# A change to a kernel

A Trainium2 kernel in raw Bass. Each change is traced through the code before it is run; then its result is given, and at the end why.

## The inputs

From the reference program:

~~~python
kernel_name = 'mk_metaformer_d1_conv_nchw128_r4_de9199'
_drawn_inputs = setup_inputs
def setup_inputs(seed: int=0):
    np.random.seed(seed)
    _w = jnp.asarray
    def _rec_inputs():
        import jax
        import jax.numpy as jnp
        _gk = jax.random.key(seed)
        x = -7.109e-05 + 0.9999 * jax.random.normal(jax.random.fold_in(_gk, 1), (8, 32, 64, 64), jnp.float32)
        return x
    x = _rec_inputs()
    def _L0_conv_setup():
        import jax, jax.numpy as jnp
        import numpy as np
        HEADS = 4
        DIM_HEAD = 32
        LN_EPS = 1e-05
        key = jax.random.key(seed)
        k1, k2, k3 = jax.random.split(key, 3)
        B, C, T, F = (8, 32, 64, 64)
        hidden = HEADS * DIM_HEAD
        x = jax.random.normal(k1, (B, C, T, F), dtype=jnp.float32)
        w_qkv = jax.random.normal(k2, (hidden * 3, C), dtype=jnp.float32) * (1.0 / np.sqrt(C))
        b_qkv = jnp.zeros((hidden * 3,), dtype=jnp.float32)
        w_out = jax.random.normal(k3, (C, hidden), dtype=jnp.float32) * (1.0 / np.sqrt(hidden))
        b_out = jnp.zeros((C,), dtype=jnp.float32)
        g_ln = jnp.ones((C,), dtype=jnp.float32)
        return {'x': x, 'w_qkv': w_qkv, 'b_qkv': b_qkv, 'w_out': w_out, 'b_out': b_out, 'g_ln': g_ln}
    _L0_conv_all = _L0_conv_setup()
    _L0_conv_in = {k: v for k, v in _L0_conv_all.items() if k in ('w_qkv', 'b_qkv', 'w_out', 'b_out', 'g_ln')}
    del _L0_conv_all
    def _L0_ffn_setup():
        import jax, jax.numpy as jnp
        import numpy as np
        B, N, D, C, E, K = (8, 2048, 32, 32, 8, 2)
        key = jax.random.key(seed)
        k0, k1, k2 = jax.random.split(key, 3)
        x = jax.random.normal(k0, (B, N, D), dtype=jnp.float32)
        router_w = jax.random.normal(k1, (D, E), dtype=jnp.float32) * 0.05
        router_b = jnp.zeros((E,), dtype=jnp.float32)
        expert_w = jax.random.normal(k2, (E, D, C), dtype=jnp.float32) * (1.0 / np.sqrt(D))
        expert_b = jnp.zeros((E, C), dtype=jnp.float32)
        return {'x': x, 'router_w': router_w, 'router_b': router_b, 'expert_w': expert_w, 'expert_b': expert_b}
    _L0_ffn_all = _L0_ffn_setup()
    _L0_ffn_in = {k: v for k, v in _L0_ffn_all.items() if k in ('router_w', 'router_b', 'expert_w', 'expert_b')}
    del _L0_ffn_all
    return {'x': x, 'L0_conv_w_qkv': _L0_conv_in['w_qkv'], 'L0_conv_b_qkv': _L0_conv_in['b_qkv'], 'L0_conv_w_out': _L0_conv_in['w_out'], 'L0_conv_b_out': _L0_conv_in['b_out'], 'L0_conv_g_ln': _L0_conv_in['g_ln'], 'L0_ffn_router_w': _L0_ffn_in['router_w'], 'L0_ffn_router_b': _L0_ffn_in['router_b'], 'L0_ffn_expert_w': _L0_ffn_in['expert_w'], 'L0_ffn_expert_b': _L0_ffn_in['expert_b']}
def setup_inputs(seed=0):
    import zlib
    import numpy as np
    out = dict(_drawn_inputs(seed))
    spreads = {'L0_conv_b_qkv': (0.0, 2.0),
     'L0_conv_b_out': (0.0, 0.1),
     'L0_conv_g_ln': (1.0, 0.2),
     'L0_ffn_router_b': (0.0, 0.1),
     'L0_ffn_expert_b': (0.0, 0.1)}
    factors = {'L0_conv_w_qkv': 8.0, 'L0_conv_w_out': 8.0}
    for name, (base, spread) in spreads.items():
        noise = np.random.default_rng([zlib.crc32(name.encode()), seed]).standard_normal(out[name].shape)
        drawn = base * np.exp(spread * noise) if base else spread * noise
        out[name] = jnp.asarray(drawn.astype(out[name].dtype))
    for name, factor in factors.items():
        out[name] = (out[name] * factor).astype(out[name].dtype)
    return out
~~~

## The kernel

This version passes the check below. Parts that the changes do not touch are left out, as marked.

~~~python
import concourse.bass as bass
from concourse import mybir
from contextlib import ExitStack
NB, C, N = 8, 32, 4096
HEADS, DH = 4, 32
CH = HEADS * DH
P = 128
G = N // P
J = P // C
T = G // J
E = 8
EPS = 1e-5
EPS_IN = 1e-6
SCALE = DH ** -0.5
QMAX, NORM, KMAX, GATE = 4, 8, 4, 8
QEXP, XT, STACK, KEXP, OUTU = 8, 2, 4, 8, 2
LAST = 26
STEPS = range(LAST)
AT_QEXP = (0, 1, 2, 3, 4, 5, 6, 7)
AT_ATTEND = (2, 3, 4, 5, 6, 7, 8, 9)
AT_HEADS = (3, 5, 7, 9)
AT_SQUARE2 = 10
AT_X2 = 13
AT_CENTER3 = 16
AT_SCALE3 = 21
AT_RSTD2 = (11, 12, 12, 13)
AT_MEAN3 = 15
AT_SQUARE3 = 18
AT_RSTD3 = (18, 19, 19, 20)
AT_SPLIT3 = 22
AT_STACK3 = (0, 1, 2, 3)
AT_ROUTER = 4
AT_ROUTE = (4, 5, 5, 6, 6, 7)
AT_RESIDUAL = 5
AT_E2 = 6
AT_GATES = 7
AT_EXPERTS = (8, 9, 10, 11, 12, 14, 15, 17)
AT_OUT = (9, 10, 11, 12, 13, 15, 16, 18)
AT_XT = (18, 19)
AT_MEAN1 = 20
AT_CENTER1 = 20
AT_SQUARE1 = 21
AT_RSTD1 = (22, 23, 23, 24)
AT_SCALE1 = 0
AT_SPLIT1 = 2
AT_STACK1 = (8, 9, 10, 11)
AT_KMAX = (9, 10, 11, 12)
AT_KROW = 13
AT_KROW_TURN = 14
AT_KROW_ADD = 15
AT_QMAX = (12, 13, 14, 15)
AT_QROWS_TURN = (15, 17)
AT_QROWS_COPY = (16, 18)
AT_KEXP = (16,17,18,19,20,20,21,21)
AT_SUMS = (17,18,19,20,21,22,22,23)
AT_CONTEXT = (23,24,25)
AT_CONTEXT_TURN = (24,25)
EKS = 4
GATEDS = 4
SETUP_V = 34
def build(nc, x, w_qkv, b_qkv, w_out, b_out, g_ln, router_w, router_b, expert_w, expert_b, out):
    f32, f16, u32, i32 = mybir.dt.float32, mybir.dt.float16, mybir.dt.uint32, mybir.dt.int32
    ALU, ACT, AX = mybir.AluOpType, mybir.ActivationFunctionType, mybir.AxisListType
    x_v = x.rearrange("b c (j t) f -> b j c (t f)", j=J)
    out_v = out.rearrange("b c (j t) f -> b j c (t f)", j=J)
    ctx = ExitStack()
    with ctx:
        def sb(name, shape, dt=f32):
            return ctx.enter_context(nc.sbuf_tensor(name, shape, dt))
        def sem(name):
            return ctx.enter_context(nc.semaphore(name))
        ident = sb("ident", [P, P])
        ident16 = sb("ident16", [P, P], f16)
        ones = sb("ones", [P, P])
        headmask = sb("headmask", [P, HEADS, C])
        ctxscale = sb("ctxscale", [P, HEADS, C])
        ctxbias = sb("ctxbias", [P, HEADS, C])
        bout_rep = sb("bout_rep", [P, C])
        bout_mean = sb("bout_mean", [P, 1])
        bout_centered = sb("bout_centered", [P, C])
        g_rep = sb("g_rep", [P, C])
        u_mean = sb("u_mean", [C + 1, HEADS])
        maxpick = sb("maxpick", [P, 16, CH], f16)
        rank = sb("rank", [P, G, E])
        row_high = sb("row_high", [P, 1])
        row_low = sb("row_low", [P, 1])
        w_nat = sb("w_nat", [P, 3, C])
        b_nat = sb("b_nat", [P, 3])
        qk_nat = sb("qk_nat", [P, 2, P])
        v_nat = sb("v_nat", [P, C + 1])
        wo_nat = sb("wo_nat", [C, P])
        wo_block = sb("wo_block", [P, HEADS, C])
        u_mat = sb("u_mat", [C + 1, P])
        NW = 2 * CH + E * C + E
        w_rows = sb("w_rows", [P, NW])
        w_high = sb("w_high", [P, NW], f16)
        w_low = sb("w_low", [P, NW], f16)
        w_stack = sb("w_stack", [P, NW], f16)
        groups = [(0, 2 * CH), (2 * CH, 2 * CH + E * C), (2 * CH + E * C, NW)]
        amax = sb("amax", [P, 3])
        gmax = sb("gmax", [3, 1])
        gpow = sb("gpow", [3, 1])
        gdiag = sb("gdiag", [3, 3])
        wscale = sb("wscale", [P, 3])
        winv = sb("winv", [P, 3])
        ws_q = w_stack[:, 0:CH]
        ws_k = w_stack[:, CH:2 * CH]
        ws_e = w_stack[:, 2 * CH:2 * CH + E * C]
        ws_r = w_stack[:, 2 * CH + E * C:NW]
        x_in = sb("x_in", [P, N // J])
        x_tok = sb("x_tok", [P, 2, G * C])
        LN = (1, 2, 3)
        centered = {k: sb(f"centered{k}", [P, G * C]) for k in LN}
        squares = {k: sb(f"squares{k}", [P, G * C]) for k in LN}
        nsum = {k: sb(f"nsum{k}", [P, G]) for k in LN}
        nmean = {k: sb(f"nmean{k}", [P, G]) for k in LN}
        vsum = {k: sb(f"vsum{k}", [P, G]) for k in LN}
        vari = {k: sb(f"vari{k}", [P, G]) for k in LN}
        root = {k: sb(f"root{k}", [P, G]) for k in LN}
        rr = {k: sb(f"rr{k}", [P, G]) for k in LN}
        ru = {k: sb(f"ru{k}", [P, G]) for k in LN}
        rstd = {k: sb(f"rstd{k}", [P, G]) for k in LN}
        xhat = sb("xhat", [P, G, C + 1])
        xhat3 = sb("xhat3", [P, G, C])
        parts = {k: sb(f"parts{k}", [P, G, P], f16) for k in (1, 3)}
        stack = {k: sb(f"stack{k}", [P, N], f16) for k in (1, 3)}
        kmax = sb("kmax", [P, KMAX])
        nkmax = sb("nkmax", [P, 1])
        kmax_nat = sb("kmax_nat", [P, P], f16)
        ws_kmax = sb("ws_kmax", [P, CH], f16)
        ek = sb("ek", [P, EKS, 4, CH])
        gnat = sb("gnat", [P, P])
        grec = sb("grec", [P, 1])
        gtr = sb("gtr", [C + 1, P])
        mix = sb("mix", [P, P])
        mixz = sb("mixz", [P, P + HEADS])
        nqmax = sb("nqmax", [P, 2, 16 * HEADS])
        qmax_nat = sb("qmax_nat", [P, 2, 2, 16 * HEADS], f16)
        qmax_tr = sb("qmax_tr", [P, 2, P], f16)
        eq = sb("eq", [P, EKS, 4 * P])
        zrec = sb("zrec", [P, 2, 4, HEADS])
        heads = sb("heads", [P, G, CH])
        pairs = sb("pairs", [P, G, 2 * C])
        scaled = sb("scaled", [P, G * C])
        gained = sb("gained", [P, G * C])
        x2 = sb("x2", [P, G * C])
        residual = sb("residual", [P, G * C])
        logit = sb("logit", [P, G, E])
        logit2 = sb("logit2", [P, G, E])
        tie1 = sb("tie1", [P, G, E])
        tie2 = sb("tie2", [P, G, E])
        one1 = sb("one1", [P, G, E])
        one2 = sb("one2", [P, G, E])
        gates = sb("gates", [P, G, E])
        top1 = sb("top1", [P, G])
        top2 = sb("top2", [P, G])
        pick1 = sb("pick1", [P, G])
        pick2 = sb("pick2", [P, G])
        gap = sb("gap", [P, G])
        e2 = sb("e2", [P, G])
        den = sb("den", [P, G])
        g1 = sb("g1", [P, G])
        g2 = sb("g2", [P, G])
        gated = sb("gated", [P, GATEDS, E, 4, C])
        y_out = sb("y_out", [P, N // J])
        wide = ctx.enter_context(nc.psum_tensor("wide", [P, 2, 1024], f32))
        narrow = ctx.enter_context(nc.psum_tensor("narrow", [P, 2, 512], f32))
        sums = ctx.enter_context(nc.psum_tensor("sums", [P, 512], f32))
        small = ctx.enter_context(nc.psum_tensor("small", [P, 512], f32))
        loaded = sem("weights_loaded")
        made = sem("constants_made")
        setup_v = sem("setup_vector_steps")
        setup_t = sem("setup_tensor_steps")
        x_loaded = sem("x_loaded")
        stored = sem("stored")
        wide_full, wide_free = sem("wide_full"), sem("wide_free")
        narrow_full, narrow_free = sem("narrow_full"), sem("narrow_free")
        small_full, small_free = sem("small_full"), sem("small_free")
        mean_ready = {k: sem(f"mean_ready{k}") for k in (1, 3)}
        center_ready = {k: sem(f"center_ready{k}") for k in LN}
        square_ready = {k: sem(f"square_ready{k}") for k in LN}
        rstd_ready = {k: sem(f"rstd_ready{k}") for k in LN}
        xhat_ready = {k: sem(f"xhat_ready{k}") for k in LN}
        high_ready = {k: sem(f"high_ready{k}") for k in (1, 3)}
        parts_ready = {k: sem(f"parts_ready{k}") for k in (1, 3)}
        kmax_nat_ready = sem("kmax_nat_ready")
        ek_used = sem("ek_used")
        mixz_ready = sem("mixz_ready")
        qmax_nat_ready = sem("qmax_nat_ready")
        x2_ready = sem("x2_ready")
        residual_ready = sem("residual_ready")
        gap_ready, e2_ready = sem("gap_ready"), sem("e2_ready")
        probs_ready, gates_ready = sem("probs_ready"), sem("gates_ready")
        gated_used = sem("gated_used")
        out_full = sem("out_full")
        y_ready = sem("y_ready")
        y_free = sem("y_free")
        ln1_v, kq_v = sem("layernorm1_vector_steps"), sem("key_query_vector_steps")
        norm_v = sem("normalise_vector_steps")
        ln23_v, route_v = sem("layernorm23_vector_steps"), sem("route_vector_steps")
        heads_p, ln2_p, gates_p = sem("heads_pool_steps"), sem("layernorm2_pool_steps"), sem("gates_pool_steps")
        LN1_V, KQ_V, LN23_V, ROUTE_V = 10, 5, 19, 14
        class Chain:
            def __init__(self, eng, s, base):
                self.eng, self.s, self.base, self.n = eng, s, base, 0
            def inc(self, ins):
                ins.then_inc(self.s, 1)
                self.n += 1
                return self
            def wait(self):
                self.eng.wait_ge(self.s, self.base + self.n)
        class Places:
            def __init__(self, i, cur, prev, nxt, ahead):
                if isinstance(i, int):
                    a, b, c, d = (min(max(i + k, 0), NB) for k in (2, 1, 0, -1))
                    self.w, self.n, self.s = 8 * b + 8 * c + 8 * d, 2 * a + 12 * b + 8 * c + 4 * d, 6 * b + d
                else:
                    self.w, self.n, self.s = 24 * i, 26 * i + 12, 7 * i + 5
                w = n = s = 0
                self.qexp, self.norm, self.gate, self.kmax, self.qmax = {}, {}, {}, {}, {}
                self.xt, self.kexp, self.stack = {}, {}, {1: {}, 3: {}}
                if prev:
                    self.logit, s = s, s + 1
                if nxt:
                    self.ktr, self.qtr, self.ctx, self.gtr, self.mix = s, s + 1, s + 3, s + 4, s + 5
                for step in STEPS:
                    for there, table, at in ((ahead, self.xt, AT_XT), (prev, self.stack[3], AT_STACK3),
                                             (cur, self.qexp, AT_QEXP), (nxt, self.stack[1], AT_STACK1),
                                             (nxt, self.kexp, AT_KEXP)):
                        for unit, its_step in enumerate(at):
                            if there and its_step == step:
                                table[unit], n = n, n + 1
                    for there, table, at in ((cur, self.norm, AT_ATTEND), (prev, self.gate, AT_EXPERTS),
                                             (nxt, self.kmax, AT_KMAX), (nxt, self.qmax, AT_QMAX)):
                        for unit, its_step in enumerate(at):
                            if there and its_step == step:
                                table[unit], w = w, w + 1
        def run(engine, iteration):
            iteration(-2, False, False, False, True)
            iteration(-1, False, False, True, True)
            iteration(0, True, False, True, True)
            with engine.Fori(1, NB - 2) as i:
                iteration(i, True, True, True, True)
            iteration(NB - 2, True, True, True, False)
            iteration(NB - 1, True, True, False, False)
            iteration(NB, False, True, False, False)
        def units(there, at, step):
            return [unit for unit, its_step in enumerate(at) if there and its_step == step]
        def wait_slot(eng, free, at, slots):
            if isinstance(at, int) and at < slots:
                return
            eng.wait_ge(free, at - slots + 1)
        block = ctx.enter_context(nc.Block())
        @block.sync
        def _(sp):
            def load(b):
                sp.dma_start(x_in[:, :], x_v[bass.ds(b, 1)].rearrange("b j c i -> (b j) c i")).then_inc(x_loaded, 16)
            load(0)
            sp.dma_start(w_nat[:, :, :], w_qkv.rearrange("(s p) c -> p s c", p=P)).then_inc(loaded, 16)
            sp.dma_start(b_nat[:, :], b_qkv.rearrange("(s p) -> p s", p=P),
                         allow_slow_non_contiguous=True).then_inc(loaded, 16)
            sp.dma_start(wo_nat[:, :], w_out).then_inc(loaded, 16)
            sp.dma_start(bout_rep[:, :], b_out.partition_broadcast(P)).then_inc(loaded, 16)
            sp.dma_start(g_rep[:, :], g_ln.partition_broadcast(P)).then_inc(loaded, 16)
            sp.wait_ge(made, 1)
            lo, hi = groups[1]
            for r in range(3):
                rows = slice(C * r, C * r + C)
                sp.dma_start(w_rows[rows, lo:hi].rearrange("d (e c) -> d e c", e=E),
                             expert_w.rearrange("e d c -> d e c")).then_inc(loaded, 16)
                sp.dma_start(w_rows[rows, hi:NW], router_w).then_inc(loaded, 16)
            for r in (96, 97):
                sp.dma_start(w_rows[r:r + 1, lo:hi],
                             expert_b.rearrange("e c -> (e c)").unsqueeze(0)).then_inc(loaded, 16)
                sp.dma_start(w_rows[r:r + 1, hi:NW], router_b.unsqueeze(0)).then_inc(loaded, 16)
            def store(b):
                sp.wait_ge(y_ready, OUTU * b + OUTU)
                sp.dma_start(out_v[bass.ds(b, 1)].rearrange("b j c i -> (b j) c i"), y_out[:, :]).then_inc(stored, 16)
                sp.wait_ge(stored, 16 * b + 16)
                sp.sem_inc(y_free, 1)
            def load_next(b):
                sp.wait_ge(mean_ready[1], b)
                load(b)
            sp.sem_inc(y_free, 1)
            load_next(1)
            load_next(2)
            with sp.Fori(1, NB - 2) as i:
                load_next(i + 2)
                store(i - 1)
            for b in range(NB - 3, NB):
                store(b)
        @block.gpsimd
        def _(pool):
            nc.gpsimd.memset(w_rows[:], 0.0).then_inc(made, 1)
            nc.gpsimd.memset(ones[:], 1.0).then_inc(made, 1)
            nc.gpsimd.memset(maxpick[:], 0.0).then_inc(made, 1)
            nc.gpsimd.memset(qk_nat[:], 0.0).then_inc(made, 1)
            nc.gpsimd.memset(kmax_nat[:], 0.0).then_inc(made, 1)
            nc.gpsimd.memset(gnat[:], 0.0).then_inc(made, 1)
            nc.gpsimd.memset(xhat[:, :, C:C + 1], 1.0).then_inc(made, 1)
            for k in (1, 3):
                nc.gpsimd.memset(parts[k][:, :, 96:P], 1.0).then_inc(made, 1)
            pool.wait_ge(made, 9)
            nc.gpsimd.affine_select(out=ident[:], in_=ones[:], pattern=[[-1, P]], compare_op=ALU.is_equal,
                                    fill=0.0, base=0, channel_multiplier=1).then_inc(made, 1)
            nc.gpsimd.affine_select(out=ident16[:], in_=ones[:], pattern=[[-1, P]], compare_op=ALU.is_equal,
                                    fill=0.0, base=0, channel_multiplier=1).then_inc(made, 1)
            nc.gpsimd.affine_select(out=headmask[:], in_=ones[:].rearrange("p (h c) -> p h c", h=HEADS),
                                    pattern=[[-DH, HEADS], [0, C]], compare_op=ALU.is_ge,
                                    fill=0.0, base=0, channel_multiplier=1).then_inc(made, 1)
            nc.gpsimd.affine_select(out=maxpick[:].rearrange("p t (h d) -> p t h d", h=HEADS),
                                    in_=maxpick[:].rearrange("p t (h d) -> p t h d", h=HEADS),
                                    pattern=[[-HEADS, 16], [-1, HEADS], [0, DH]], compare_op=ALU.not_equal,
                                    fill=1.0, base=0, channel_multiplier=1).then_inc(made, 1)
            nc.gpsimd.affine_select(out=row_high[:], in_=ones[:, 0:1], pattern=[[0, 1]], compare_op=ALU.is_ge,
                                    fill=0.0, base=63, channel_multiplier=-1).then_inc(made, 1)
            nc.gpsimd.affine_select(out=row_low[:], in_=ones[:, 0:1], pattern=[[0, 1]], compare_op=ALU.is_ge,
                                    fill=0.0, base=-64, channel_multiplier=1).then_inc(made, 1)
            pool.wait_ge(made, 15)
            nc.gpsimd.affine_select(out=headmask[:], in_=headmask[:], pattern=[[DH, HEADS], [0, C]],
                                    compare_op=ALU.is_ge, fill=0.0, base=DH - 1,
                                    channel_multiplier=-1).then_inc(made, 1)
            nc.gpsimd.affine_select(out=maxpick[:].rearrange("p t (h d) -> p t h d", h=HEADS),
                                    in_=maxpick[:].rearrange("p t (h d) -> p t h d", h=HEADS),
                                    pattern=[[-HEADS, 16], [-1, HEADS], [0, DH]], compare_op=ALU.not_equal,
                                    fill=1.0, base=-64, channel_multiplier=1).then_inc(made, 1)
            nc.gpsimd.affine_select(out=row_high[:], in_=row_high[:], pattern=[[0, 1]], compare_op=ALU.not_equal,
                                    fill=1.0, base=-96, channel_multiplier=1).then_inc(made, 1)
            nc.gpsimd.affine_select(out=row_low[:], in_=row_low[:], pattern=[[0, 1]], compare_op=ALU.is_ge,
                                    fill=0.0, base=95, channel_multiplier=-1).then_inc(made, 1)
            pool.wait_ge(made, 19)
            nc.gpsimd.affine_select(out=row_low[:], in_=row_low[:], pattern=[[0, 1]], compare_op=ALU.not_equal,
                                    fill=1.0, base=-97, channel_multiplier=1).then_inc(made, 1)
            nc.gpsimd.iota(rank[:], pattern=[[0, G], [-1, E]], base=E, channel_multiplier=0,
                           allow_small_or_imprecise_dtypes=True).then_inc(made, 1)
            def per_tile(stat):
                return stat[:].unsqueeze(2).broadcast_to([P, G, C])
            def tiles(flat):
                return flat.rearrange("p (g c) -> p g c", c=C)
            def center(k, src, b):
                pool.wait_ge(mean_ready[k], b + 1)
                nc.gpsimd.tensor_tensor(tiles(centered[k][:]), tiles(src), per_tile(nmean[k]),
                                        ALU.add).then_inc(center_ready[k], 1)
            def scale(k, dst, b):
                pool.wait_ge(rstd_ready[k], b + 1)
                return nc.gpsimd.tensor_tensor(dst, tiles(centered[k][:]), per_tile(rstd[k]), ALU.mult)
            def over_experts(stat):
                return stat[:].unsqueeze(2).broadcast_to([P, G, E])
            def make_gates(c, g):
                pool.wait_ge(probs_ready, g + 1)
                c.inc(nc.gpsimd.tensor_tensor(one1[:], one1[:], over_experts(g1), ALU.mult))
                c.inc(nc.gpsimd.tensor_tensor(one2[:], one2[:], over_experts(g2), ALU.mult))
                c.wait()
                nc.gpsimd.tensor_tensor(gates[:], one1[:], one2[:], ALU.add).then_inc(gates_ready, 1)
            def sum_heads(pos, c, f, q):
                pool.wait_ge(wide_free, pos.w + pos.norm[2 * q + 1] + 1)
                here = slice(8 * q, 8 * q + 8)
                c.inc(nc.gpsimd.tensor_tensor(pairs[:, here, :], heads[:, here, 0:2 * C], heads[:, here, 2 * C:4 * C],
                                              ALU.add))
                c.wait()
                c.inc(nc.gpsimd.tensor_tensor(tiles(centered[2][:])[:, here, :], pairs[:, here, 0:C],
                                              pairs[:, here, C:2 * C], ALU.add))
                c.wait()
                nc.gpsimd.tensor_tensor(tiles(gained[:])[:, here, :], tiles(centered[2][:])[:, here, :],
                                        g_rep[:].unsqueeze(1).broadcast_to([P, 8, C]),
                                        ALU.mult).then_inc(center_ready[2], 1)
# ... lines 367 to 394 left out
        def _(act):
            act.wait_ge(setup_v, SETUP_V)
            def square(k, b):
                act.wait_ge(center_ready[k], 4 * b + 4 if k == 2 else b + 1)
                nc.scalar.activation(squares[k][:], centered[k][:], ACT.Square).then_inc(square_ready[k], 1)
            def copy_stack(k, pos, u):
                act.wait_ge(narrow_full, pos.n + pos.stack[k][u] + 1)
                nc.scalar.copy(stack[k][:, 1024 * u:1024 * u + 1024],
                               narrow[:, pos.stack[k][u] % 2, :].bitcast(f16)).then_inc(narrow_free, 1)
            def high_parts(k, b, src):
                act.wait_ge(xhat_ready[k], b + 1)
                nc.scalar.copy(parts[k][:, :, 0:C], src).then_inc(high_ready[k], 1)
                nc.scalar.copy(parts[k][:, :, 2 * C:3 * C], src).then_inc(parts_ready[k], 1)
            def key_exp(pos, n, u):
                act.wait_ge(narrow_full, pos.n + pos.kexp[u] + 1)
                if not (isinstance(n, int) and KEXP * n + u < EKS):
                    act.wait_ge(ek_used, KEXP * n + u - EKS + 1)
                nc.scalar.activation(ek[:, u % EKS, :, :].rearrange("p a b -> p (a b)"),
                                     narrow[:, pos.kexp[u] % 2, :], ACT.Exp,
                                     scale=wscale[:, 0:1]).then_inc(narrow_free, 1)
            def query_exp(pos, u):
                act.wait_ge(narrow_full, pos.n + pos.qexp[u] + 1)
                if u >= EKS:
                    act.wait_ge(wide_full, pos.w + pos.norm[u - EKS] + 1)
                nc.scalar.activation(eq[:, u % EKS, :], narrow[:, pos.qexp[u] % 2, :], ACT.Exp,
                                     scale=wscale[:, 0:1]).then_inc(narrow_free, 1)
            def copy_output(g, u):
                act.wait_ge(out_full, OUTU * g + u + 1)
                if u == 0:
                    act.wait_ge(y_free, g + 1)
                nc.scalar.copy(y_out[:, 512 * u:512 * u + 512], sums[:, :]).then_inc(y_ready, 1)
            def iteration(i, cur, prev, nxt, ahead):
                f, g, n, m, pos = i, i - 1, i + 1, i + 2, Places(i, cur, prev, nxt, ahead)
                for step in STEPS:
                    for u in units(ahead, AT_XT, step):
# ... lines 430 to 432 left out
                        nc.scalar.copy(x_tok[:, m % 2, 512 * u:512 * u + 512],
                                       narrow[:, pos.xt[u] % 2, :]).then_inc(narrow_free, 1)
                    for u in units(prev, AT_STACK3, step):
                        copy_stack(3, pos, u)
# ... lines 437 to 457 left out
                    if cur and step == AT_SQUARE3:
                        square(3, f)
                    for u in units(nxt, AT_KEXP, step):
                        key_exp(pos, n, u)
                    if prev and step in AT_OUT[3::4]:
# ... lines 463 to 467 left out
        def _(dve):
# ... lines 469 to 529 left out
            def tiles(flat):
                return flat.rearrange("p (g c) -> p g c", c=C)
            def over_experts(stat):
                return stat[:].unsqueeze(2).broadcast_to([P, G, E])
            def mean(k, c, src):
                c.inc(nc.vector.tensor_reduce(nsum[k][:], tiles(src), AX.X, ALU.add, negate=True))
                c.wait()
                nc.vector.tensor_scalar(nmean[k][:], nsum[k][:], 1.0 / C, None, ALU.mult).then_inc(mean_ready[k], 1)
# ... lines 538 to 568 left out
            def low_part(k, b, src):
                dve.wait_ge(high_ready[k], b + 1)
                nc.vector.tensor_tensor(parts[k][:, :, C:2 * C], src, parts[k][:, :, 0:C],
                                        ALU.subtract).then_inc(parts_ready[k], 1)
            def query_max(pos, c, u):
                half = u // 2
                dve.wait_ge(wide_full, pos.w + pos.qmax[u] + 1)
                nc.vector.tensor_reduce(nqmax[:, half, 32 * (u % 2):32 * (u % 2) + 32],
                                        wide[:, pos.qmax[u] % 2, :].rearrange("p (a d) -> p a d", d=DH),
                                        AX.X, ALU.max, negate=True).then_inc(wide_free, 1)
                if u % 2:
                    dve.wait_ge(wide_free, pos.w + pos.qmax[u] + 1)
                    c.inc(nc.vector.tensor_copy(qmax_nat[:, half, 0, :], nqmax[:, half, :]))
                    c.wait()
                    nc.vector.tensor_tensor(qmax_nat[:, half, 1, :], nqmax[:, half, :], qmax_nat[:, half, 0, :],
                                            ALU.subtract).then_inc(qmax_nat_ready, 1)
            def copy_query_max(pos, half):
                dve.wait_ge(small_full, pos.s + pos.qtr + half + 1)
                nc.vector.tensor_copy(qmax_tr[:, half, :],
                                      small[:, 0:P // 2].bitcast(f16)).then_inc(small_free, 1)
            def normalise(pos, c, u):
                dve.wait_ge(wide_full, pos.w + pos.norm[u] + 1)
                src = wide[:, pos.norm[u] % 2, :].rearrange("p (t c) -> p t c", t=4)
                c.inc(nc.vector.reciprocal(zrec[:, u % 2, :, :], src[:, :, P:P + HEADS]))
                c.wait()
                nc.vector.tensor_tensor(
                    heads[:, 4 * u:4 * u + 4, :].rearrange("p t (h c) -> p t h c", h=HEADS),
                    src[:, :, 0:P].rearrange("p t (h c) -> p t h c", h=HEADS),
                    zrec[:, u % 2, :, :].unsqueeze(3).broadcast_to([P, 4, HEADS, C]),
                    ALU.mult).then_inc(wide_free, 1)
            def key_max(pos, u):
                dve.wait_ge(wide_full, pos.w + pos.kmax[u] + 1)
                nc.vector.tensor_reduce(kmax[:, u:u + 1], wide[:, pos.kmax[u] % 2, :], AX.X,
                                        ALU.max).then_inc(wide_free, 1)
            def key_max_parts(pos, c):
                dve.wait_ge(wide_free, pos.w + pos.kmax[KMAX - 1] + 1)
                c.inc(nc.vector.tensor_reduce(nkmax[:], kmax[:], AX.X, ALU.max, negate=True))
                c.wait()
                c.inc(nc.vector.tensor_copy(kmax_nat[:, 98:99], nkmax[:]))
                c.wait()
                nc.vector.tensor_tensor(kmax_nat[:, 99:100], nkmax[:], kmax_nat[:, 98:99],
                                        ALU.subtract).then_inc(kmax_nat_ready, 1)
            def weights_with_key_max(pos):
                dve.wait_ge(small_full, pos.s + pos.ktr + 1)
                nc.vector.tensor_tensor(ws_kmax[:], ws_k, small[:, 0:P // 2].bitcast(f16),
                                        ALU.add).then_inc(small_free, 1)
            def context(pos, c, n, part):
                if part == 0:
                    dve.wait_ge(small_full, pos.s + pos.ctx + 1)
                    c.inc(nc.vector.reciprocal(grec[:], small[:, C:C + 1]))
                    c.wait()
                    nc.vector.tensor_scalar(gnat[:, 0:C + 1], small[:, 0:C + 1], grec[:], None,
                                            ALU.mult).then_inc(small_free, 1)
                elif part == 1:
                    dve.wait_ge(small_full, pos.s + pos.gtr + 1)
                    nc.vector.tensor_copy(gtr[:], small[0:C + 1, 0:P]).then_inc(small_free, 1)
                else:
                    dve.wait_ge(small_full, pos.s + pos.mix + 1)
                    nc.vector.tensor_tensor(mix[:], small[:, 0:P], ctxscale[:].rearrange("p h c -> p (h c)"),
                                            ALU.mult).then_inc(small_free, 1)
                    dve.wait_ge(small_free, pos.s + pos.mix + 1)
                    nc.vector.tensor_tensor(mixz[:, 0:P], mix[:], ctxbias[:].rearrange("p h c -> p (h c)"),
                                            ALU.add).then_inc(mixz_ready, 1)
            def route(pos, c, g, part):
                def step(ins):
                    c.inc(ins)
                    c.wait()
                if part == 0:
                    dve.wait_ge(small_free, pos.s + pos.logit + 1)
                    step(nc.vector.tensor_reduce(top1[:], logit[:], AX.X, ALU.max))
                    step(nc.vector.tensor_tensor(tie1[:], logit[:], over_experts(top1), ALU.is_equal))
                elif part == 1:
                    step(nc.vector.tensor_tensor(tie1[:], tie1[:], rank[:], ALU.mult))
                    step(nc.vector.tensor_reduce(pick1[:], tie1[:], AX.X, ALU.max))
                elif part == 2:
                    step(nc.vector.tensor_tensor(one1[:], tie1[:], over_experts(pick1), ALU.is_equal))
                    step(nc.vector.scalar_tensor_tensor(logit2[:].rearrange("p g e -> p (g e)"),
                                                        one1[:].rearrange("p g e -> p (g e)"), -3.0e38,
                                                        logit[:].rearrange("p g e -> p (g e)"), ALU.mult, ALU.add))
                elif part == 3:
                    step(nc.vector.tensor_reduce(top2[:], logit2[:], AX.X, ALU.max))
                    nc.vector.tensor_tensor(gap[:], top2[:], top1[:], ALU.subtract).then_inc(gap_ready, 1)
                    step(nc.vector.tensor_tensor(tie2[:], logit2[:], over_experts(top2), ALU.is_equal))
                elif part == 4:
                    step(nc.vector.tensor_tensor(tie2[:], tie2[:], rank[:], ALU.mult))
                    step(nc.vector.tensor_reduce(pick2[:], tie2[:], AX.X, ALU.max))
                    step(nc.vector.tensor_tensor(one2[:], tie2[:], over_experts(pick2), ALU.is_equal))
                elif part == 5:
                    dve.wait_ge(e2_ready, g + 1)
                    step(nc.vector.tensor_scalar(den[:], e2[:], 1.0, None, ALU.add))
                    step(nc.vector.reciprocal(g1[:], den[:]))
                    step(nc.vector.tensor_scalar(g1[:], g1[:], wscale[:, 1:2], None, ALU.mult))
                    nc.vector.tensor_tensor(g2[:], g1[:], e2[:], ALU.mult).then_inc(probs_ready, 1)
            def gate(pos, g, u):
                dve.wait_ge(wide_full, pos.w + pos.gate[u] + 1)
                if u == 0:
                    dve.wait_ge(gates_ready, g + 1)
                if u >= GATEDS:
                    dve.wait_ge(gated_used, GATE * g + u - GATEDS + 1)
                nc.vector.tensor_tensor(
                    gated[:, u % GATEDS, :, :, :].rearrange("p e t c -> p t e c"),
                    wide[:, pos.gate[u] % 2, :].rearrange("p (t e c) -> p t e c", t=4, e=E),
                    gates[:, 4 * u:4 * u + 4, :].unsqueeze(3).broadcast_to([P, 4, E, C]),
                    ALU.mult).then_inc(wide_free, 1)
            def iteration(i, cur, prev, nxt, ahead):
                f, g, n, m, pos = i, i - 1, i + 1, i + 2, Places(i, cur, prev, nxt, ahead)
                c1, ckq, cn = Chain(dve, ln1_v, LN1_V * m), Chain(dve, kq_v, KQ_V * n), Chain(dve, norm_v, NORM * f)
                c23, cr = Chain(dve, ln23_v, LN23_V * f), Chain(dve, route_v, ROUTE_V * g)
                for step in STEPS:
                    if ahead and step == AT_MEAN1:
                        dve.wait_ge(narrow_free, pos.n + pos.xt[XT - 1] + 1)
                        mean(1, c1, x_tok[:, m % 2, :])
                    for u in units(cur, AT_ATTEND, step):
                        normalise(pos, cn, u)
                    for part in units(nxt, AT_CONTEXT, step):
                        context(pos, ckq, n, part)
                    for part in units(ahead, AT_RSTD1, step):
                        inverse_root(1, c1, m, EPS_IN, part)
                    for part in units(prev, AT_ROUTE, step):
                        route(pos, cr, g, part)
                    if nxt and step == AT_SPLIT1:
                        low_part(1, n, xhat[:, :, 0:C])
                    for u in units(prev, AT_EXPERTS, step):
                        gate(pos, g, u)
                    for u in units(nxt, AT_KMAX, step):
                        key_max(pos, u)
                    if nxt and step == AT_KROW:
                        key_max_parts(pos, ckq)
                    for u in units(nxt, AT_QMAX, step):
                        query_max(pos, ckq, u)
                    if nxt and step == AT_KROW_ADD:
                        weights_with_key_max(pos)
                    for part in units(cur, AT_RSTD2, step):
                        inverse_root(2, c23, f, EPS, part)
                    if cur and step == AT_MEAN3:
                        dve.wait_ge(x2_ready, f + 1)
                        mean(3, c23, x2[:])
                    for half in units(nxt, AT_QROWS_COPY, step):
                        copy_query_max(pos, half)
                    for part in units(cur, AT_RSTD3, step):
                        inverse_root(3, c23, f, EPS, part)
                    if cur and step == AT_SPLIT3:
                        low_part(3, f, xhat3[:])
                assert not ahead or c1.n == LN1_V, c1.n
                assert not nxt or ckq.n == KQ_V, ckq.n
                assert not cur or c23.n == LN23_V, c23.n
                assert not prev or cr.n == ROUTE_V, cr.n
            run(dve, iteration)
        @block.tensor
        def _(pe):
            def mm(dst, lhs, rhs, start=True, stop=True):
                return nc.tensor.matmul(dst, lhs, rhs, start=start, stop=stop)
            def tr(dst, src, idt, start=True, stop=True):
                return nc.tensor.matmul(dst, src, idt, is_transpose=True, start=start, stop=stop)
            pe.wait_ge(made, 11)
            pe.wait_ge(setup_v, 7)
            for s in range(2):
                tr(wide[:, 0, P * s:P * s + P], qk_nat[:, s, :], ident[:])
            tr(wide[:, 0, 256:256 + C], wo_nat[:, :], ident[0:C, 0:C]).then_inc(setup_t, 1)
            pe.wait_ge(setup_v, 18)
            tr(wide[0:3, 1, 0:P], amax[:, :], ident[:])
            mm(wide[0:C + 1, 1, 512:512 + P], v_nat[:, :],
               wo_block[:].rearrange("p h c -> p (h c)")).then_inc(setup_t, 1)
            pe.wait_ge(setup_v, 25)
            mm(wide[:, 0, 0:3], ones[0:3, :], gdiag[:, :]).then_inc(setup_t, 1)
            pe.wait_ge(setup_v, SETUP_V)
            def to_tokens(pos, m, u):
                if u == 0:
                    pe.wait_ge(x_loaded, 16 * m + 16)
                wait_slot(pe, narrow_free, pos.n + pos.xt[u], 2)
                for t in range(4):
                    ins = tr(narrow[:, pos.xt[u] % 2, P * t:P * t + P],
                             x_in[:, 512 * u + P * t:512 * u + P * t + P], ident[:])
                ins.then_inc(narrow_full, 1)
            def query_logits_by_token(pos, u):
                wait_slot(pe, wide_free, pos.w + pos.qmax[u], 2)
                for t in range(8):
                    tile = P * (8 * u + t)
                    ins = mm(wide[:, pos.qmax[u] % 2, P * t:P * t + P], stack[1][:, tile:tile + P], ws_q)
                ins.then_inc(wide_full, 1)
            def query_max_rows(pos, n, half):
                pe.wait_ge(qmax_nat_ready, 2 * n + half + 1)
                wait_slot(pe, small_free, pos.s + pos.qtr + half, 1)
                tr(small[:, 0:P // 2].bitcast(f16),
                   qmax_nat[:, half, :, :].rearrange("p a b -> p (a b)"), ident16[:]).then_inc(small_full, 1)
            def attend(pos, u):
                pe.wait_ge(narrow_free, pos.n + pos.qexp[u] + 1)
                wait_slot(pe, wide_free, pos.w + pos.norm[u], 2)
                for t in range(4):
                    ins = mm(wide[:, pos.norm[u] % 2, 256 * t:256 * t + P + HEADS],
                             eq[:, u % EKS, P * t:P * t + P], mixz[:, :])
                ins.then_inc(wide_full, 1)
            def query_logits(pos, u):
                half = u // 4
                wait_slot(pe, narrow_free, pos.n + pos.qexp[u], 2)
                slot = pos.qexp[u] % 2
                mm(narrow[:, slot, :], ws_q, stack[1][:, 512 * u:512 * u + 512], stop=False)
                for t in range(4):
                    ins = mm(narrow[:, slot, P * t:P * t + P], maxpick[:, 4 * (u % 4) + t, :],
                             qmax_tr[:, half, :], start=False, stop=(t == 3))
                ins.then_inc(narrow_full, 1)
            def make_stack(k, pos, b, u):
                if u == 0:
                    pe.wait_ge(parts_ready[k], 2 * b + 2)
                wait_slot(pe, narrow_free, pos.n + pos.stack[k][u], 2)
                for t in range(8):
                    ins = tr(narrow[:, pos.stack[k][u] % 2, P // 2 * t:P // 2 * t + P // 2].bitcast(f16),
                             parts[k][:, 8 * u + t, :], ident16[:])
                ins.then_inc(narrow_full, 1)
            def key_logits_by_channel(pos, u):
                pe.wait_ge(narrow_free, pos.n + pos.stack[1][u] + 1)
                wait_slot(pe, wide_free, pos.w + pos.kmax[u], 2)
                for h in range(2):
                    at = 1024 * u + 512 * h
                    ins = mm(wide[:, pos.kmax[u] % 2, 512 * h:512 * h + 512], ws_k, stack[1][:, at:at + 512])
                ins.then_inc(wide_full, 1)
            def key_logits_by_token(pos, u):
                if u == 0:
                    pe.wait_ge(small_free, pos.s + pos.ktr + 1)
                wait_slot(pe, narrow_free, pos.n + pos.kexp[u], 2)
                for t in range(4):
                    tile = P * (4 * u + t)
                    ins = mm(narrow[:, pos.kexp[u] % 2, P * t:P * t + P], stack[1][:, tile:tile + P], ws_kmax[:])
                ins.then_inc(narrow_full, 1)
            def sum_context(pos, n, u):
                pe.wait_ge(narrow_free, pos.n + pos.kexp[u] + 1)
                if u == 0:
                    wait_slot(pe, small_free, pos.s + pos.ctx, 1)
                for t in range(4):
                    ins = mm(small[:, 0:C + 1], ek[:, u % EKS, t, :], xhat[:, 4 * u + t, :],
                             start=(u == 0 and t == 0), stop=(u == KEXP - 1 and t == 3))
                ins.then_inc(ek_used, 1)
                if u == KEXP - 1:
                    pe.wait_ge(ek_used, KEXP * n + KEXP)
                    pe.sem_inc(small_full, 1)
            def key_max_row(pos, f):
                pe.wait_ge(kmax_nat_ready, f + 1)
                wait_slot(pe, small_free, pos.s + pos.ktr, 1)
                tr(small[:, 0:P // 2].bitcast(f16), kmax_nat[:, :], ident16[:]).then_inc(small_full, 1)
            def mix_context(pos, part):
                if part == 0:
                    wait_slot(pe, small_free, pos.s + pos.gtr, 1)
                    tr(small[:, 0:P], gnat[:, :], ident[:]).then_inc(small_full, 1)
                else:
                    pe.wait_ge(small_free, pos.s + pos.gtr + 1)
                    mm(small[:, 0:P], gtr[:, :], u_mat[:, :]).then_inc(small_full, 1)
            def router(pos):
                pe.wait_ge(narrow_free, pos.n + pos.stack[3][STACK - 1] + 1)
                wait_slot(pe, small_free, pos.s + pos.logit, 1)
                for t in range(G):
                    ins = mm(small[:, E * t:E * t + E], stack[3][:, P * t:P * t + P], ws_r)
                ins.then_inc(small_full, 1)
            def experts(pos, u):
                wait_slot(pe, wide_free, pos.w + pos.gate[u], 2)
                for t in range(4):
                    tile = P * (4 * u + t)
                    ins = mm(wide[:, pos.gate[u] % 2, 256 * t:256 * t + 256], stack[3][:, tile:tile + P], ws_e)
                ins.then_inc(wide_full, 1)
            def add_experts(pos, g, v):
                pe.wait_ge(wide_free, pos.w + pos.gate[v] + 1)
                if v == 0:
                    pe.wait_ge(residual_ready, g + 1)
                if v % 4 == 0:
                    if not (isinstance(g, int) and g == 0 and v == 0):
                        pe.wait_ge(y_ready, OUTU * g + v // 4)
                dst = sums[:, P * (v % 4):P * (v % 4) + P]
                for e in range(E):
                    ins = tr(dst, gated[:, v % GATEDS, e, :, :].rearrange("p t c -> p (t c)"), ident[:], start=(e == 0), stop=False)
                ins.then_inc(gated_used, 1)
                ins = tr(dst, residual[:, P * v:P * v + P], ident[:], start=False, stop=True)
                if v % 4 == 3:
                    ins.then_inc(out_full, 1)
            def iteration(i, cur, prev, nxt, ahead):
                f, g, n, m, pos = i, i - 1, i + 1, i + 2, Places(i, cur, prev, nxt, ahead)
                for step in STEPS:
                    for u in units(ahead, AT_XT, step):
                        to_tokens(pos, m, u)
                    for u in units(prev, AT_STACK3, step):
                        make_stack(3, pos, g, u)
                    for u in units(cur, AT_QEXP, step):
                        query_logits(pos, u)
                    for u in units(nxt, AT_STACK1, step):
                        make_stack(1, pos, n, u)
                    if prev and step == AT_ROUTER:
                        router(pos)
                    for u in units(nxt, AT_KEXP, step):
                        key_logits_by_token(pos, u)
                    for u in units(cur, AT_ATTEND, step):
# ... lines 857 to 859 left out
                    for u in units(prev, AT_EXPERTS, step):
                        experts(pos, u)
                    for u in units(nxt, AT_KMAX, step):
                        key_logits_by_channel(pos, u)
                    if nxt and step == AT_KROW_TURN:
                        key_max_row(pos, n)
                    for u in units(nxt, AT_QMAX, step):
                        query_logits_by_token(pos, u)
                    for u in units(prev, AT_OUT, step):
                        add_experts(pos, g, u)
                    for half in units(nxt, AT_QROWS_TURN, step):
                        query_max_rows(pos, n, half)
                    for u in units(nxt, AT_SUMS, step):
                        sum_context(pos, n, u)
                    for part in units(nxt, AT_CONTEXT_TURN, step):
                        mix_context(pos, part)
            run(pe, iteration)
_INS = ['x', 'L0_conv_w_qkv', 'L0_conv_b_qkv', 'L0_conv_w_out', 'L0_conv_b_out', 'L0_conv_g_ln',
        'L0_ffn_router_w', 'L0_ffn_router_b', 'L0_ffn_expert_w', 'L0_ffn_expert_b']
def kernel(**inputs):
# ... lines 880 to 885 left out
    for name in _INS:
        a = _np.ascontiguousarray(inputs[name])
        arrays[f"in_{name}_dram"] = a
        args.append(nc.dram_tensor(f"in_{name}_dram", a.shape, _mybir.dt.from_np(a.dtype), kind="ExternalInput").ap())
    out = nc.dram_tensor("out_dram", (8, 32, 64, 64), _mybir.dt.float32, kind="ExternalOutput").ap()
# ... lines 891 to 894 left out
~~~

## The check

Each version is built for the chip and then run in the instruction-level simulator with its race detector on. The run must end, and the outputs must be finite and agree with the reference within bounds. A version can fail by a data race, a semaphore race, a deadlock, NaN or inf, wrong values, a read of memory that it has not written, or a refusal by the build. The simulator fills memory that was never written with NaN and refuses most reads of bytes that still belong to an earlier tile. The race detector takes semaphore waits and drains, with what follows from them, as order. Queue order serves between TensorE's matmuls and transposes, except in the row-tile case below; on another engine it does not order a compute instruction's write after an earlier compute instruction's read, whatever the distance. It also counts as data races, when nothing orders them, two engines on one PSUM bank and 32-partition quadrant, reads included; two matmuls from different row tiles of one tiling mode into one bank and quadrant; and two Pool instructions in which different Q7 cores both read or both write the same 16 partitions, the cores being counted from each operand's start partition. A wait on an engine's compute instruction covers its earlier compute instructions. Most reads of SBUF or PSUM bytes last written under another tensor's name are refused, padding included.

## Change 1, to the kernel above

~~~diff
--- before.py
+++ after.py
@@ -44,13 +44,13 @@
 AT_SCALE1 = 0
 AT_SPLIT1 = 2
 AT_STACK1 = (8, 9, 10, 11)
-AT_KMAX = (9, 10, 11, 12)
-AT_KROW = 13
-AT_KROW_TURN = 14
+AT_KMAX = (12, 13, 13, 14)
+AT_KROW = 14
+AT_KROW_TURN = 15
 AT_KROW_ADD = 15
-AT_QMAX = (12, 13, 14, 15)
-AT_QROWS_TURN = (15, 17)
-AT_QROWS_COPY = (16, 18)
+AT_QMAX = (9, 10, 11, 12)
+AT_QROWS_TURN = (12, 14)
+AT_QROWS_COPY = (13, 15)
 AT_KEXP = (16,17,18,19,20,20,21,21)
 AT_SUMS = (17,18,19,20,21,22,22,23)
 AT_CONTEXT = (23,24,25)
@@ -222,7 +222,7 @@
                 if prev:
                     self.logit, s = s, s + 1
                 if nxt:
-                    self.ktr, self.qtr, self.ctx, self.gtr, self.mix = s, s + 1, s + 3, s + 4, s + 5
+                    self.qtr, self.ktr, self.ctx, self.gtr, self.mix = s, s + 2, s + 3, s + 4, s + 5
                 for step in STEPS:
                     for there, table, at in ((ahead, self.xt, AT_XT), (prev, self.stack[3], AT_STACK3),
                                              (cur, self.qexp, AT_QEXP), (nxt, self.stack[1], AT_STACK1),
~~~

### Trace

1. The diff, hunk by hunk.
 - Hunk 1: `AT_KMAX` goes from 9..12 to (12, 13, 13, 14). `AT_KROW` goes to 14 and `AT_KROW_TURN` to 15, while `AT_KROW_ADD` stays 15. `AT_QMAX` goes from 12..15 to (9, 10, 11, 12), `AT_QROWS_TURN` to (12, 14) and `AT_QROWS_COPY` to (13, 15). These touch `wide`, `small`, `stack[1]`, `nqmax`, `qmax_nat`, `qmax_tr` and `kmax`, with the counts of `wide_*` and `small_*`.
 - Hunk 2: in `Places`, `qtr` becomes s (two units) and `ktr` becomes s + 2; `ctx`, `gtr` and `mix` keep s + 3, s + 4, s + 5.

2. Numbering of `wide`. `Places` numbers units by step, with tables in the order norm, gate, kmax, qmax inside a step. PE issues attend, experts, KMAX, QMAX in the same order. At step 12 kmax[0] is numbered before qmax[3], and PE calls `key_logits_by_channel` before `query_logits_by_token`. On DVE, `key_max` also precedes `query_max`. The totals stay 4 and 4, so the base `self.w` is unaffected. The numbering is consistent.

3. Who makes `stack[1]`, and what orders its readers? PE's `make_stack(1, ...)` transposes into `narrow`. ACT's `copy_stack` then writes `stack[k][:, 1024 * u:1024 * u + 1024]` and increments `narrow_free`. A reader on PE therefore needs `narrow_free >= pos.n + pos.stack[1][u] + 1`.
 - `key_logits_by_channel` has exactly that: `pe.wait_ge(narrow_free, pos.n + pos.stack[1][u] + 1)`.
 - `query_logits_by_token` has only `wait_slot(pe, wide_free, pos.w + pos.qmax[u], 2)`, and it reads `stack[1][:, tile:tile + P]` for tiles 8u..8u+7, which are columns 1024u..1024u+1023.

 Before the change, KMAX units 0..3 stood at steps 9..12, and at step 12 KMAX unit 3 ran ahead of QMAX unit 0. All four waits had thus passed on PE's queue before the first query read. Now QMAX unit 0 is at step 9 and the first KMAX at step 12.

4. Does some other wait close this on the first trip, i = -1 (only nxt and ahead)? `Places(-1)` has a = 1 and b = c = d = 0, so n = 2, w = 0, s = 0.
 - The narrow units are stack[1][0..3] = 0..3, at absolute 2..5.
 - Step 8: `make_stack` u = 0 waits `narrow_free >= 1` for its slot.
 - Step 9: `make_stack` u = 1 (absolute 3) waits `narrow_free >= 3 - 2 + 1 = 2`. That covers the two x_tok copies, absolute 0 and 1. The copy of stack unit 0 would be the third increment.
 - Step 9 then: `query_logits_by_token(pos, 0)` has w + qmax[0] = 0, and `wait_slot` returns at `at < slots`. There is no wait at all.

 The matmul reads `stack[1]` columns 0..1023 with no edge from ACT's write of those bytes. This is an unordered read and write of SBUF on two engines. Engines synchronise only through semaphores, as the Trainium skill's architecture page states, and PE's program order says nothing about ACT.

5. Later units of that trip.
 - Step 10: `make_stack` u = 2 (absolute 4) waits `narrow_free >= 3`, which covers stack unit 0 only. QMAX unit 1 then reads unit 1, whose copy is the fourth increment. Its slot test, at = 1, also returns.
 - Step 11: `narrow_free >= 4`, and unit 2 is read, which needs 5. `wide_free >= 1` comes from `query_max` unit 0, which waited only on PE.
 - Step 12: KMAX unit 0 comes first and waits `narrow_free >= 3`; QMAX unit 3 needs 6.

 Each unit is one short. Could timing hide it? PE's gap between units is eight transposes, while ACT copies 1024 columns at about one per cycle at 1.2 GHz, roughly 1 µs with its fixed cost. The overlap is real, and on this first trip the bytes have never been written, so NaN may be read as well.

6. A middle trip. At step 9 PE also runs `attend` unit 7, waiting on the qexp count, and `experts` unit 1 through a `wide_free` slot. Those narrow counts precede the stack[1] units, and the `wide_free` increments come from DVE's normalise and gate, none of which follows the stack copy of that unit. The lines of the loop around `attend` are partly left out, but trip -1 does not enter them because `cur` is False. The race stands there.

7. `small`, from hunk 2. PE order is qtr half 0 at step 12, half 1 at step 14, ktr at step 15, then ctx. The numbers s, s+1, s+2 match. On DVE, half 0 is copied at step 13, and at step 15 both `weights_with_key_max` and `copy_query_max` half 1 are due. In DVE's `iteration`, `if nxt and step == AT_KROW_ADD: weights_with_key_max(pos)` stands before the `AT_QROWS_COPY` loop. Does that order agree with ktr after qtr?

8. Trip -1, with numbers. `weights_with_key_max` waits `small_full >= 0 + 2 + 1 = 3`. The third increment is that of `key_max_row`, which waits `wait_slot(pe, small_free, 2, 1)`, so `small_free >= 2`. The increments of `small_free` are half 0 (first) and half 1 (second), and half 1 sits behind `weights_with_key_max` on DVE's queue. DVE waits for PE and PE waits for DVE. A deadlock at step 15 follows too, on every schedule.

9. Remaining places, briefly.
 - `key_max_parts` at step 14 waits for kmax[3], produced at step 14 and reduced earlier in the same DVE step; that closes.
 - `query_max` at u = 3 waits `wide_free >= w + qmax[3] + 1`, its own increment; that also closes.
 - `kq_v` steps: `ckq` now counts the query steps first, but still 1 + 1 + 1 + 1 + 1 = 5, so the assert holds.
 - `qmax_tr` half 0 is rewritten at step 13. The current batch's readers are the query logits at steps 0..7, earlier on PE. `attend` followed those through `narrow_free`, and DVE's normalise followed `attend` at step 9, so the rewrite is ordered.
 - No buffer changed size, and no operand is new to its engine.

10. Weighing. Two faults are certain: the unordered PE read of `stack[1]` against ACT's copy, from step 9 of trip -1, and the DVE/PE cycle on `small` at step 15 of the same trip. The race is met six steps earlier, on a read with no wait at all, and the race detector would meet it before the queues stop. NaN from the unwritten `stack[1]` is a by-product of that same race. The forecast is a data race first, with the deadlock as the next candidate.

Verdict before the run: it fails with a data race (chance of passing: 2 in 100).

### Result

The version read memory that it had not written, or went out of bounds.

~~~text
RuntimeError: Attempt to read data for sbuf tensor stack1 (id: 74) accessed memory that's uninitialized
~~~

## Trying a fix

Steps 3 and 4 found it: `stack1` is `stack[1]`, read unwritten by the query matmul. The id 74 ties to no printed number. `query_logits_by_token` must wait for its unit's copy, and step 8's cycle needs `AT_KROW_ADD` after `copy_query_max` half 1.

~~~diff
--- before.py
+++ after.py
@@ -48,5 +48,5 @@
 AT_KROW = 14
 AT_KROW_TURN = 15
-AT_KROW_ADD = 15
+AT_KROW_ADD = 16
 AT_QMAX = (9, 10, 11, 12)
 AT_QROWS_TURN = (12, 14)
@@ -742,4 +742,5 @@
                 ins.then_inc(narrow_full, 1)
             def query_logits_by_token(pos, u):
+                pe.wait_ge(narrow_free, pos.n + pos.stack[1][u] + 1)
                 wait_slot(pe, wide_free, pos.w + pos.qmax[u], 2)
                 for t in range(8):
~~~

Query unit u reads exactly the 1024 columns of copy u, which the new wait covers at steps 9 to 12, where the key units waited before. At step 16 the add follows both query copies and precedes key logits through `small_free`. The remaining risk is that PE at step 15 now waits for the copy behind DVE's `mean(3, ...)`, whose Pool producer is left out. Neither count base moves, so passing is likely. Chance of passing: 88 in 100.

The patched version passed the check.

The run confirms that the two lines together suffice under the check; no chip ran the patched version. The wait cures the read. Moving `AT_KROW_ADD` should cure step 8's cycle, but no run tested either line alone. The earlier QMAX order is kept; the add now shares step 16 with the first key logits. The forecast guessed in naming a "Pool producer": the lines that make `x2` are left out. ACT's calls of `copy_stack` for k = 1 are left out too, so the try took their place in ACT's order from `make_stack` and the counts.

## Why change 1 failed

The check refuses most reads of never-written memory, and the message reports such a refusal. The missing edge is from ACT's `copy_stack` to PE's query matmul. Before the change, the waits of the KMAX units in `key_logits_by_channel`, all ahead of QMAX on PE's queue, supplied it. The message does not name the instruction; QMAX unit 0 is likely.

A chip lacks the edge too. The Trainium skill's architecture page says that engines synchronise only through semaphores. The matmul could read stale bytes; the softmax shift may cancel a finite wrong maximum, so the damage need not show in the output, and no chip run is shown here.

The trace in hindsight. Steps 3 and 4 found the cause. Step 10 misfiled it: "a data race first", with the unwritten read called "a by-product". It assumed without checking that the race report would come before the refused read. Step 4's own numbers, with `copy_stack` as the writer and trip -1 as its first trip, showed a read of never-written bytes whenever PE ran ahead. Step 5 said "NaN may be read as well", whereas the simulator refused the read.

Step 5's "Each unit is one short" is also false. Unit 3 needs `narrow_free >= 6`, while `make_stack` u = 3 established 4 and KMAX unit 0 at step 12 asks only 3, so it is two short.

The deadlock of steps 7 and 8 holds in the code but no run reported it, since the refusal came first. The patched version lacks it: `copy_query_max` half 1 stays at step 15 and `AT_KROW_ADD` is 16, so `small_free` reaches 2 before DVE waits for the third `small_full`.

To carry over. When a reordering moves a reader ahead of the unit whose semaphore wait had covered it, recount what is established before its read, on the first trip and on a later one. If the producer's first write is not covered, the check may refuse a read of unwritten memory instead of reporting a race.
